# A change to a kernel

A Trainium2 kernel in raw Bass. Each change is traced through the code before it is run; then its result is given, and at the end why.

## The inputs

From the reference program:

~~~python
kernel_name = 'mk_macaron_d1_jaxref_r8_d968ab'
_drawn_inputs = setup_inputs
def setup_inputs(seed: int=0):
    np.random.seed(seed)
    _w = jnp.asarray
    def _L0_attn_setup():
        import jax, jax.numpy as jnp
        import numpy as np
        D_MODEL = 128
        N_HEADS = 4
        N_KV_HEADS = 2
        HEAD_DIM = D_MODEL // N_HEADS
        N_REP = N_HEADS // N_KV_HEADS
        EPS_RMS = 1e-06
        EPS_NORM = 1e-12
        def _rmsnorm(x, w):
            var = jnp.mean(jnp.square(x), axis=-1, keepdims=True)
            return x * jax.lax.rsqrt(var + EPS_RMS) * w
        def _l2norm(x):
            n = jnp.sqrt(jnp.sum(jnp.square(x), axis=-1, keepdims=True))
            return x / jnp.maximum(n, EPS_NORM)
        key = jax.random.key(seed)
        ks = jax.random.split(key, 8)
        B, L = (2, 512)
        s = 0.02
        return {'x': jax.random.normal(ks[0], (B, L, D_MODEL), dtype=jnp.float32), 'norm_w': jnp.ones((D_MODEL,), dtype=jnp.float32), 'Wq': jax.random.normal(ks[1], (D_MODEL, N_HEADS * HEAD_DIM), dtype=jnp.float32) * s, 'Wk': jax.random.normal(ks[2], (D_MODEL, N_KV_HEADS * HEAD_DIM), dtype=jnp.float32) * s, 'Wv': jax.random.normal(ks[3], (D_MODEL, N_KV_HEADS * HEAD_DIM), dtype=jnp.float32) * s, 'Wo': jax.random.normal(ks[4], (N_HEADS * HEAD_DIM, D_MODEL), dtype=jnp.float32) * s, 'gate': jnp.asarray(0.1, dtype=jnp.float32), 'log_temperature': jnp.asarray(np.log(10.0), dtype=jnp.float32)}
    _L0_attn_in = _L0_attn_setup()
    def _L0_ffn_setup():
        import jax, jax.numpy as jnp
        import numpy as np
        DIM = 128
        HIDDEN = 384
        SCALE = 1.0 / 127.0
        def _dequant(w_int, dtype):
            return w_int.astype(dtype) * jnp.asarray(SCALE, dtype)
        key = jax.random.key(seed)
        k_x, k_g, k_u, k_d = jax.random.split(key, 4)
        x = jax.random.normal(k_x, (4, 256, DIM), dtype=jnp.float32)
        w_gate = jax.random.randint(k_g, (HIDDEN, DIM), -127, 128, dtype=jnp.int32)
        w_up = jax.random.randint(k_u, (HIDDEN, DIM), -127, 128, dtype=jnp.int32)
        w_down = jax.random.randint(k_d, (DIM, HIDDEN), -127, 128, dtype=jnp.int32)
        return {'x': x, 'w_gate': w_gate, 'w_up': w_up, 'w_down': w_down}
    _L0_ffn_in = _L0_ffn_setup()
    _d = {'L0_attn_x': _L0_attn_in['x'], 'L0_attn_norm_w': _L0_attn_in['norm_w'], 'L0_attn_Wq': _L0_attn_in['Wq'], 'L0_attn_Wk': _L0_attn_in['Wk'], 'L0_attn_Wv': _L0_attn_in['Wv'], 'L0_attn_Wo': _L0_attn_in['Wo'], 'L0_attn_gate': _L0_attn_in['gate'], 'L0_attn_log_temperature': _L0_attn_in['log_temperature'], 'L0_ffn_w_gate': _L0_ffn_in['w_gate'], 'L0_ffn_w_up': _L0_ffn_in['w_up'], 'L0_ffn_w_down': _L0_ffn_in['w_down']}
    _x0 = _d['L0_attn_x']
    _d['L0_attn_x'] = jax.random.normal(jax.random.fold_in(jax.random.key(seed), 1), (8, 1024, 128), dtype=_x0.dtype)
    del _x0
    return _d
def setup_inputs(seed=0):
    import zlib
    import numpy as np
    out = dict(_drawn_inputs(seed))
    spreads = {'L0_attn_norm_w': (1.0, 0.6)}
    factors = {'L0_attn_Wq': 64.0, 'L0_attn_Wk': 64.0, 'L0_attn_Wv': 64.0, 'L0_attn_Wo': 64.0}
    for name, (base, spread) in spreads.items():
        noise = np.random.default_rng([zlib.crc32(name.encode()), seed]).standard_normal(out[name].shape)
        drawn = base * np.exp(spread * noise) if base else spread * noise
        out[name] = jnp.asarray(drawn.astype(out[name].dtype))
    for name, factor in factors.items():
        out[name] = (out[name] * factor).astype(out[name].dtype)
    return out
~~~

## The kernel

This version passes the check below. Parts that the changes do not touch are left out, as marked.

~~~python
import concourse.bass as bass
from concourse import mybir
from contextlib import ExitStack
dt = mybir.dt
ALU = mybir.AluOpType
ACT = mybir.ActivationFunctionType
AXX = mybir.AxisListType.X
def macaron_kernel(nc, x, norm_w, wq, wk, wv, wo, gate, log_temp, w_gate, w_up, w_down, out):
    f32, f16, bf16, i32 = dt.float32, dt.float16, dt.bfloat16, dt.int32
    P = 128
    B, L, D = x.shape
    HID = w_gate.shape[0]
    NJ = HID // P
# ... lines 14 to 17 left out
    TPC = 4
    CH = TPC * P
    NT = B * L // P
    NC = NT // TPC
# ... lines 22 to 28 left out
    ot = out.rearrange("b l d -> (b l) d").rearrange("(t p) d -> p t d", p=P)
    ctx = ExitStack()
    with ctx:
        def sb(name, shape, d=f32):
            return ctx.enter_context(nc.sbuf_tensor(name, shape, d))
        def sem(name):
            return ctx.enter_context(nc.semaphore(name))
        X = sb("X", [P, NT, D])
# ... lines 37 to 63 left out
        k_ffn = sb("k_ffn", [P, 1])
        k_lim = sb("k_lim", [P, 1])
        k_exp = sb("k_exp", [P, 1])
        k_wo = sb("k_wo", [P, 1])
        gate_t = sb("gate_t", [P, 1])
        lt_t = sb("lt_t", [P, 1])
# ... lines 70 to 76 stand in the diff
        XS = [w_words[:, i * CH:(i + 1) * CH].bitcast(f16).rearrange("p (s t n) -> p s t n", s=2, t=TPC)
              for i in range(2)]
        NW = 1
        WD = sb("WD", [P, NW, P])
        SG = sb("SG", [P, NJ, CH])
        H = [sb(f"H{i}", [P, NJ, CH]) for i in range(2)]
        CUT = CH
        HH = [sb(f"HH{i}", [P, NJ * CH - CUT], f16) for i in range(2)]
        HL = [sb(f"HL{i}", [P, NJ * CH - CUT], f16) for i in range(2)]
# ... lines 86 to 107 left out
        PVS = sb("PVS", [P, 2, CH])
        RD = sb("RD", [P, CH])
# ... lines 110 to 112 left out
        ON = sb("ON", [P, CH])
        OH = sb("OH", [P, CH], f16)
        OL = sb("OL", [P, CH], f16)
        ps = ctx.enter_context(nc.psum_tensor("ps", [P, 8, CH], f32))
        bank = [ps[:, 2 * i:2 * i + 2, :] for i in range(4)]
        G, U = ps[:, 0:NJ, :], ps[:, NJ:2 * NJ, :]
        XP = bank[3][:, 0, :]
        DN = bank[3][:, 1, :].rearrange("p (t d) -> p t d", t=TPC)
        SCORES = bank[0:2]
        PVD = bank[2][:, :, :]
# ... lines 123 to 125 left out
        loads = [(0, 1), (1, 2)] + [(c, c + 2) for c in range(2, NC, 2)]
        s_xin = [sem(f"s_xin{i}") for i in range(len(loads))]
        s_w = [sem(f"s_w{i}") for i in range(3)]
        s_lt, s_gate_in = sem("s_lt"), sem("s_gate_in")
        s_low, s_wtl = sem("s_low"), sem("s_wtl")
        (s_cast, s_wo_in, s_one, s_wready, s_wprep, s_wt, s_wpe, s_kact, s_const, s_hot) = [sem("s_" + n) for n in (
            "cast", "wo_in", "one", "wready", "wprep", "wt", "wpe", "kact", "const", "hot")]
        (s_stat, s_rstd, s_xn, s_xh, s_xl, s_gate, s_up, s_silu, s_h, s_hh, s_hl, s_dn,
         s_res, s_out, s_wd) = [sem("s_" + n) for n in (
            "stat", "rstd", "xn", "xh", "xl", "gate", "up", "silu", "h", "hh", "hl", "dn",
            "res", "out", "wd")]
        (a_stat, a_rstd, a_coef, a_xn, a_y, a_xh, a_xl, a_sq, a_ss, a_inv, a_qn, a_hi, a_h2, a_lo, a_full,
# ... lines 138 to 143 stand in the diff
        def w_part(r):
            lo, hi = w_parts[r]
            return w_bank[r].bitcast(f16).rearrange("p (j n) -> p j n", n=P)[:, 0:hi - lo, :]
        block = ctx.enter_context(nc.Block())
        def drive(eng, step, n, head, tail):
            for i in range(head):
                step(i, i)
            with eng.Fori(0, (n - head - tail) // 2) as it:
                for u in range(2):
                    step(head + u, it * 2 + (head + u))
            for i in range(n - tail, n):
# ... lines 155 to 161 stand in the diff
                    if 0 <= k + off < NC and (op, k + off) not in early:
                        op(k + off, c + off)
            def single(i):
                step(i, i)
                if i in after:
                    after[i]()
            if not loop:
                for i in range(-hi, NC - lo):
                    single(i)
                return
            for i in range(-hi, first):
                single(i)
            with eng.Fori(0, (last - first) // 2) as it:
                for u in range(2):
                    step(first + u, it * 2 + (first + u))
            for i in range(last, NC - lo):
                single(i)
        def tiles(c):
            return X[:, bass.ds(c * TPC, TPC), :] if not isinstance(c, int) else \
                X[:, c * TPC:(c + 1) * TPC, :]
        def tile(c, t):
            if isinstance(c, int):
                return X[:, c * TPC + t, :]
            return X[:, bass.ds(c * TPC + t, 1), :].rearrange("p t d -> p (t d)")
        def o_norm(e, m, first=False):
            e.wait_ge(a_pvc, 2 * m + 2)
            if not first:
                e.wait_ge(a_ol, m)
# ... lines 190 to 195 stand in the diff
            e.wait_ge(a_pvc, 2 * m + 2)
            e.wait_ge(a_ol, m)
# ... lines 198 to 205 stand in the diff
        def o_lo(e, m):
            e.wait_ge(a_oh, m + 1)
            e.tensor_tensor(OL[:, :], ON[:, :], OH[:, :], ALU.subtract).then_inc(a_ol, 1)
        def group(g):
            ph, c = divmod(g, NC)
            return [0, 1, 2, 2, 3, 4][c] if g < 6 else 2 + c // 2 if not ph else NC // 2 + 2 + c // 2
        def loaded(e, c):
            for i, (lo, hi) in enumerate(loads):
                if lo <= c < hi:
                    e.wait_ge(s_xin[i], 16)
        def hidden_16(k):
            return H[k % 2].rearrange("p j n -> p (j n)")[:, CUT:]
        def ffn_dve(e, ph, only=None, after={}, between={}):
            def stats(k, c):
                if ph == 0:
                    loaded(e, c)
                g = c + NC * ph
# ... lines 223 to 227 left out
            def aggregate(k, c):
                e.wait_ge(s_stat, 2 * (c + NC * ph) + 1)
                if ph:
                    e.wait_ge(s_rstd, 3 * group(NC))
# ... lines 232 to 234 left out
            def moments(k, c):
                stats(k, c)
                aggregate(k, c)
            def hidden(k, c):
                g = c + NC * ph
                e.wait_ge(s_silu, g + 1)
                e.wait_ge(s_up, g + 1)
                if k >= 2 or ph:
                    e.wait_ge(s_dn, g - 1)
# ... lines 244 to 257 stand in the diff
                        .then_inc(a_last, 1)
            def x_lo(k, c):
                e.wait_ge(s_xl, c)
                e.wait_ge(s_xh, c + 1)
                e.tensor_tensor(XS[k % 2][:, 1, :, :], XN[k % 2][:, :, :], XS[k % 2][:, 0, :, :],
                                ALU.subtract).then_inc(s_xl, 1)
            if only is not None:
                ops = dict(stats=stats, aggregate=aggregate, moments=moments, hidden=hidden, x_lo=x_lo)
                for name, c in only:
                    ops[name](c, c)
                return
# ... lines 269 to 275 stand in the diff
                g = c + NC * ph
                r = 3 * group(g)
# ... lines 278 to 280 left out
                if ph:
                    e.wait_ge(s_xn, NC)
                e.tensor_tensor(nb, mean, minus[:, 0:n, :], ALU.mult)
                e.tensor_tensor(rs, var, eps_ln[:, 0:n, :], ALU.add).then_inc(s_rstd, 1)
# ... lines 285 to 287 left out
                e.tensor_tensor(nb, nb, rs, ALU.mult).then_inc(s_rstd, 1)
            def rstd_first(k, c):
                rstd(k, c, 1)
            def rstd_pair(k, c):
                if not ph and c in (4, 5):
                    rstd(k, c, 1)
                elif c % 2 == 0:
                    rstd(k, c)
            def x_hi(k, c):
                g = c + NC * ph
# ... lines 298 to 300 left out
            def x_lo(k, c):
                e.wait_ge(s_xh, c + NC * ph + 1)
                if not ph and k == 2:
                    e.wait_ge(s_xl, 2)
# ... lines 305 to 319 stand in the diff
                    ops[name](c, c)
# ... lines 321 to 328 stand in the diff
                e.wait_ge(s_rstd, 3 * group(g) + 3)
                if k >= 2 or ph:
# ... lines 331 to 335 left out
            def x_hi(k, c):
                g = c + NC * ph
# ... lines 338 to 343 left out
            def silu(k, c):
                g = c + NC * ph
                e.wait_ge(s_gate, g + 1)
                if k >= 1 or ph:
# ... lines 348 to 358 stand in the diff
            if only is not None:
                ops = dict(normalise=normalise, x_hi=x_hi, silu=silu)
                for name, c in only:
                    ops[name](c, c)
# ... lines 363 to 373 stand in the diff
                    for a, (wp, xp) in enumerate(passes):
                        i = e.matmul(out[:, j, :], WT[:, wp, w * NJ + j, :], XT[k % 2][:, xp, :],
                                     start=a == 0, stop=a == len(passes) - 1)
                return i
            def gate_(k, c):
                g = c + NC * ph
# ... lines 380 to 382 left out
                if ph == 0 and k == 0:
                    e.wait_ge(s_wt, 1)
                    if low:
                        e.wait_ge(s_wtl, 3)
                if ph and k == 0:
                    e.wait_ge(a_exp, 2 * NG * B)
                products(k, 0, G).then_inc(s_gate, 1)
            def up(k, c):
                g = c + NC * ph
                if k >= 1 or ph:
                    e.wait_ge(s_h, g)
                if ph == 0 and k == 0:
                    e.wait_ge(s_wt, 2)
# ... lines 396 to 438 stand in the diff
            return i_
        groups = [(qc, i) for qc in range(QCS) for i in range(TPC * (qc + 1))]
        NG = len(groups)
        G0 = TPC
        USES = {0: [("qkv", 0, 0), ("qkv", 0, 1)], 1: [("qkv", 1, 0), ("qkv", 1, 1)],
                3: [("wo", 1)], 8: [("rows", 0)], 10: [("wo", 0)], 11: [("rows", 1)]}
        MOVED = {0: [], 1: [], 3: USES[0], 4: USES[1]}
# ... lines 446 to 450 left out
        def bank_uses(shift):
            def planned(us):
                return [v for u in us
# ... lines 454 to 459 stand in the diff
                  [(k, u) for k in range(B) for g in range(NG) for u in uses_in(k, g)]
            reads = {a_cp: 0, a_free: 0}
            USE = {}
            for n, (k, u) in enumerate(seq):
                s = a_cp if u[0] == "qkv" else a_free
                reads[s] += 1
                USE[k, u] = (n, s, reads[s])
            in_batch = [u for g in range(NG) for u in uses_in(1, g)]
            PER = {a_cp: sum(u[0] == "qkv" for u in in_batch),
                   a_free: sum(u[0] != "qkv" for u in in_batch), a_full: len(in_batch)}
            def home(n):
                return XP if n < 4 else MB[n % 2]
            def at_batch(s, k, b, v):
                return v if k is None or isinstance(b, int) else v + (b - k) * PER[s]
            def await_full(e, k, b, u):
                n = USE[k, u][0]
                e.wait_ge(a_full, at_batch(a_full, k, b, n + 1))
                return home(n)
            def await_read(e, k, b, u):
                n, s, v = USE[k, u]
                e.wait_ge(s, at_batch(s, k, b, v))
            return uses_in, await_full, await_read, seq, USE, home
# ... lines 482 to 488 stand in the diff
                n = width(g)
                G = b * NG + g
                if k * NG + g >= 1:
                    e.wait_ge(a_exp, 2 * G + hp - 1)
                if hp == 0 and i == 0:
                    e.wait_ge((d_u if shift else d_t)[qc], b * 16 + 16)
                diag = i >= TPC * qc
                for h in range(2):
                    o = SCORES[hp][:, h, 0:n]
                    i_ = e.matmul(o, QKT[k % 2][:, i // TPC, NH + hp, i % TPC * P:(i % TPC + 1) * P],
                                  QKT[k % 2][:, qc, 2 * hp + h, CH - n:CH], start=True, stop=True)
                if diag:
                    for h in range(2):
                        i_ = e.matmul(SCORES[hp][:, h, 0:P], ident16[:, :], causal[:, :], start=False,
                                      stop=True, skip_group_check=True)
                i_.then_inc(a_s, 1)
            def weigh(k, b, g):
                qc, i = groups[g]
                n = width(g)
                G = b * NG + g
                e.wait_ge(a_exp, 2 * G + 2)
                again = i == 0 and k * QCS + qc >= 1
                if again:
                    e.wait_ge(a_pvc, 2 * (b * QCS + qc) - 1)
# ... lines 513 to 517 left out
                if again:
                    e.wait_ge(a_pvc, 2 * (b * QCS + qc))
# ... lines 520 to 523 left out
                i_.then_inc(a_pv, 1)
            def use(k, b, u):
                rb = 0 if k is None else b + 1 if u[0] != "wo" else b - u[1]
                n = USE[k, u][0]
                dst = home(n)
# ... lines 529 to 532 left out
                if n >= 4:
                    pk, pu = seq[n - 2]
                    if k is None or isinstance(b, int):
                        await_read(e, pk, pk, pu)
                    else:
                        await_read(e, pk, b + (pk - k), pu)
# ... lines 539 to 558 left out
                else:
                    e.wait_ge(a_ol, rb * 2 + u[1] + 1)
                    i_ = project(e, dst)
                i_.then_inc(a_full, 1)
            if first is not None:
                use(None, None, ("qkv",) + first)
                return
            early = [u for k, u in seq if k is None and u[0] != "qkv" and u[:2] != ("m", 1)]
            late = [u for k, u in seq if k is None and u[0] != "qkv" and u not in early]
            e.wait_ge(a_cp, 4)
            e.wait_ge(s_h, NC)
            if shift:
                e.wait_ge(s_res, NC)
                for u in early:
                    use(None, None, u)
            def keep_running(n):
                for _ in range(n):
                    e.matmul(XP, ident16[:, :], WT[:, 0, 0:4, :].rearrange("p j n -> p (j n)"), start=True,
                             stop=True)
            if not shift:
# ... lines 579 to 581 left out
            if not shift:
                keep_running(5)
            def step(k, b):
                for g in range(NG):
                    if g + 1 < NG:
                        scores(k, b, g + 1, 0)
                        scores(k, b, g + 1, 1)
# ... lines 589 to 594 stand in the diff
                            use(None, None, u)
                    if k == 0 and g == 3:
                        e.wait_ge(s_res, NC)
# ... lines 598 to 603 stand in the diff
            _, await_full, await_read, _, _, _ = bank_uses(shift)
            def exps(k, b, g):
                n = width(g)
                G = b * NG + g
                for hp in range(2):
                    e.wait_ge(a_s, 2 * G + hp + 1)
                    if hp == 0 and k * NG + g >= 2:
                        e.wait_ge(a_pv, G - 1)
                    e.activation(PT[g % 2][:, 2 * hp:2 * hp + 2, 0:n], SCORES[hp][:, :, 0:n], ACT.Exp,
                                 scale=k_exp[:, 0:1]).then_inc(a_exp, 1)
            def x_hi(m, half):
# ... lines 615 to 627 left out
            def squares(kk, m, k, b, half):
                await_read(e, k, b, ("qkv", half, 1))
# ... lines 630 to 634 left out
            def stack_hi(m, half):
                e.wait_ge(a_qn, m + 1)
                if not (isinstance(m, int) and m < 2):
                    e.wait_ge((d_u if shift else d_t)[half], (m - half) * 8)
                e.activation(ST[half][:, :, :, 0, :].rearrange("p h t d -> p t h d"),
                             QN[half][:, :, :, :], ACT.Copy).then_inc(a_hi, 1)
            def pv_out(m, G, first=False):
                e.wait_ge(a_pv, G)
                if not first:
                    e.wait_ge(a_on, m)
                for i in range(2):
                    e.activation(PVS[:, i, :], PVD[:, i, :], ACT.Copy).then_inc(a_pvc, 1)
            if first is not None:
                what, half, *c = first
                if what == "v_out":
                    v_out(0, half, None, None, half, *c)
                elif what == "squares":
                    squares(0, half, None, None, half)
                else:
                    stack_hi(half, half)
# ... lines 655 to 661 stand in the diff
                    if g == 0 and k >= 1:
                        pv_out(b * 2 - 1, b * NG)
                    if g == G0 and k >= 1:
                        pv_out(b * 2, b * NG + G0)
                    if g + 1 < NG:
                        exps(k, b, g + 1)
                    elif k + 1 < B:
                        exps(k + 1, b + 1, 0)
                    if g == 2 and k >= 1:
                        o_hi(e, b * 2 - 1)
                    if g == 8:
                        o_hi(e, b * 2)
                    if k == B - 1 and g in HEAD:
                        ffn_act(e, 1, [("normalise", HEAD[g])])
                    if k == 0 and g == G0 - 1:
                        pv_out(0, G0, True)
                    if k + 1 < B:
                        if k == 0 and g == 1:
                            x_hi(3, 1)
# ... lines 681 to 684 left out
                        if g_ in (5, 6):
                            stack_hi(m0 + (g_ == 6), int(g_ == 6))
                    if k + 2 < B and g in (9, 10):
# ... lines 688 to 694 stand in the diff
                rstds_b(m, q)
            def rstds_a(m, q):
                e.wait_ge(a_stat, 2 * m + 2)
                if not (isinstance(m, int) and m < 4):
                    e.wait_ge(a_y, m - 3)
                e.tensor_tensor(rv[q], AMV[q][:, :, 1], eps_ln[:, 0, :], ALU.add).then_inc(a_coef, 1)
                e.wait_ge(a_coef, 5 * m - 9)
                e.tensor_tensor(RMS[q], rv[q], eps_rms[:, :], ALU.mult).then_inc(a_coef, 1)
                e.wait_ge(a_coef, 5 * m - 8)
                e.tensor_tensor(RMS[q], RMS[q], AMV[q][:, :, 1], ALU.add)
                e.tensor_tensor(rv[q], rv[q], nhalf[:, 0, :], ALU.pow).then_inc(a_coef, 1)
            def rstds_b(m, q):
                e.wait_ge(a_coef, 5 * m - 7)
                e.tensor_tensor(RMS[q], RMS[q], nhalf[:, 0, :], ALU.pow).then_inc(a_rstd, 1)
                e.tensor_tensor(A1[q], rv[q], one[:, :], ALU.add).then_inc(a_coef, 1)
                e.tensor_tensor(B1[q], rv[q], AMV[q][:, :, 0], ALU.mult).then_inc(a_coef, 1)
# ... lines 711 to 713 left out
            def x_lo(m, half):
# ... lines 715 to 718 left out
                e.tensor_tensor(AS[half][:, 1, :, :], AN[half][:, :, :], AS[half][:, 0, :, :],
                                ALU.subtract).then_inc(a_xl, 1)
            def stack_lo(m, half):
# ... lines 722 to 725 left out
                e.tensor_tensor(ST[half][:, NH:NQK, :, 1, :], qn[:, NH:NQK, :, :],
                                ST[half][:, NH:NQK, :, 0, :], ALU.subtract).then_inc(a_lo, 1)
# ... lines 728 to 734 left out
            def step(k, b):
                m0 = 2 * (b + 1)
                nxt = k + 1 < B
# ... lines 738 to 758 left out
        def att_dve(e, shift, first=None):
            _, await_full, await_read, _, _, _ = bank_uses(shift)
            def stats(m, c, q):
                if isinstance(m, int) and m < 4:
                    e.wait_ge(s_res, m + 1)
# ... lines 764 to 775 left out
            def normalise(m, c, q, part=(0, TPC)):
# ... lines 777 to 796 left out
            def sums(m, half):
                e.wait_ge(a_sq, m + 1)
                e.tensor_reduce(SS[half][:, :, :], SQ[:, :, :].rearrange("p t (h d) -> p t h d", d=HD),
                                AXX, ALU.add).then_inc(a_ss, 1)
                e.wait_ge(a_ss, 2 * m + 1)
                e.tensor_scalar(SS[half][:, :, :], SS[half][:, :, :], 1.0 / (QSCALE * QSCALE), k_lim[:, 0:1],
                                ALU.mult, ALU.max).then_inc(a_ss, 1)
            def root(done, n, S2, Y, T, rounds=(0, 3)):
                if rounds[0] == 0:
                    e.tensor_scalar(Y.bitcast(i32), S2.bitcast(i32), -0.5, float(0x5f3759df), ALU.mult,
                                    ALU.add).then_inc(done, 1)
                for r in range(*rounds):
                    e.wait_ge(done, n + 3 * r + 1)
                    e.scalar_tensor_tensor(T, Y, -0.5, S2, ALU.mult, ALU.mult).then_inc(done, 1)
                    e.wait_ge(done, n + 3 * r + 2)
                    e.tensor_tensor(T, T, Y, ALU.mult).then_inc(done, 1)
                    e.wait_ge(done, n + 3 * r + 3)
                    e.scalar_tensor_tensor(Y, T, 1.5, Y, ALU.add, ALU.mult).then_inc(done, 1)
# ... lines 815 to 817 left out
            def first_factors(part):
# ... lines 819 to 821 left out
                if part == 0:
                    e.wait_ge(a_stat, 4)
                    e.wait_ge(s_wtl, 3)
                    e.tensor_scalar(V1[:, 0, :, :], var, LN_EPS, None, ALU.add).then_inc(a_fac, 1)
# ... lines 826 to 836 left out
                e.tensor_tensor(B4[:, 0:2, :], Y[:, 0, :, :], mean, ALU.mult).then_inc(a_fac, 1)
# ... lines 838 to 853 left out
            def rows(m, k, b, half):
# ... lines 855 to 860 left out
                await_read(e, k, b, ("m", half, NH - 1, TPC - 1, half))
# ... lines 862 to 865 left out
                e.tensor_scalar(st[0], MN[:, :, :], -1.0, None, ALU.mult).then_inc(a_mx, 1)
# ... lines 867 to 869 left out
            def wo_out(k, b, u, c):
                src = await_full(e, k, b, u).rearrange("p (t d) -> p t d", t=TPC)
                e.scalar_tensor_tensor(tiles(c), src, k_wo[:, 0:1], tiles(c), ALU.mult, ALU.add)\
                    .then_inc(a_free, 1)
# ... lines 874 to 907 left out
            def step(k, b):
                m0 = (b + 1) * 2
                nxt = k + 1 < B
# ... lines 911 to 916 left out
                if not nxt:
                    ffn_dve(e, 1, [("moments", c) for c in range(4)])
                if later:
                    stats(m0 + 3, m0 + 3, q + 1)
                if nxt:
# ... lines 922 to 924 left out
                if k >= 1:
                    wo_out(k, b, ("wo", 1), b * 2 - 1)
                if nxt:
# ... lines 928 to 931 left out
                if nxt:
# ... lines 933 to 936 left out
                if later:
                    normalise(m0 + 2, m0 + 2, q)
                    normalise(m0 + 3, m0 + 3, q + 1)
                if nxt:
# ... lines 941 to 953 stand in the diff
        def by_heat(e, att, hot, rest=lambda: None):
            with e.If(hot < 1):
                att(e, False)
                rest()
            with e.Else():
                att(e, True)
                rest()
        def turn_ffn(e, ph, c):
            g = c + NC * ph
# ... lines 963 to 975 left out
        def turn(e, shift):
# ... lines 977 to 980 left out
            def qk(m):
                e.wait_ge(a_lo, m + 1)
                e.wait_ge(a_h2, m + 1)
                if m // QCS >= 2:
                    e.wait_ge(a_exp, (m // QCS - 1) * 2 * NG)
# ... lines 986 to 997 left out
        def _(e):
            e.dma_start(X[:, 0:TPC, :], xt[:, 0:TPC, :]).then_inc(s_xin[0], 16)
# ... lines 1000 to 1004 left out
            e.dma_start(X[:, TPC:2 * TPC, :], xt[:, TPC:2 * TPC, :]).then_inc(s_xin[1], 16)
            for c in range(NC):
                if 2 + c < len(loads):
                    lo, hi = loads[2 + c]
                    e.dma_start(X[:, lo * TPC:hi * TPC, :], xt[:, lo * TPC:hi * TPC, :])\
# ... lines 1010 to 1013 left out
            hot = is_hot(e)
            def store(c):
                e.wait_ge(s_res, NC + c + 1)
                e.dma_start(ot[:, c * TPC:(c + 1) * TPC, :], X[:, c * TPC:(c + 1) * TPC, :])\
                    .then_inc(s_out, 16)
            def finish():
# ... lines 1020 to 1028 stand in the diff
            e.memset(ident16[:, :], 0.0)
            e.memset(ident32[:, :], 0.0)
            e.memset(causal[:, :], 0.0)
# ... lines 1032 to 1047 left out
            ffn_pool(e, 0, [("rstd_first", 0), ("x_lo", 0), ("rstd_first", 1)])
            def down_weights():
                e.wait_ge(s_wtl, 3)
                e.tensor_tensor(WD[:, :, :], WT[:, 0, 2 * NJ:2 * NJ + NW, :],
                                WT[:, 1, 2 * NJ:2 * NJ + NW, :], ALU.add).then_inc(s_wd, 1)
            def first(*stages):
# ... lines 1054 to 1062 left out
        def _(e):
# ... lines 1064 to 1067 left out
            e.dma_start(qkvo[:, NQKV:], wo).then_inc(s_wo_in, 16)
            e.dma_start(lt_t[:, :], bass.AP(log_temp.tensor, 0, on_all)).then_inc(s_lt, 16)
            e.dma_start(gate_t[:, :], bass.AP(gate.tensor, 0, on_all)).then_inc(s_gate_in, 16)
            e.wait_ge(s_const, 1)
            e.activation(warm[:, :], eps_ln[:, 0, 0:1], ACT.Exp)
            ffn_act(e, 0, [("normalise", 0)])
            e.wait_ge(s_cast, 2)
            ffn_act(e, 0, [("x_hi", 0)])
# ... lines 1076 to 1078 left out
            def weights_out(r):
                e.wait_ge(s_wpe, 3 + r)
                lo, hi = w_parts[r]
                e.activation(w16[:, lo:hi, :], w_part(r), ACT.Copy).then_inc(s_wt, 1)
            weights_out(0)
            ffn_act(e, 0, [("normalise", 1), ("x_hi", 1)])
            weights_out(1)
            e.wait_ge(s_wready, 1)
            ffn_act(e, 0, [("silu", 0)])
            hot = is_hot(e)
            def first(*stages):
                return lambda: [att_act(e, False, stage) for stage in stages]
            ffn_act(e, 0, None, {13: first(("v_out", 0, 0), ("v_out", 0, 1), ("squares", 0)),
                                 14: first(("v_out", 1, 0)),
                                 15: first(("stack_hi", 0), ("v_out", 1, 1), ("squares", 1))})
            e.activation(warm[:, :], lt_t[:, :], ACT.Exp)
            att_act(e, False, ("stack_hi", 1))
            e.wait_ge(s_wready, 2)
# ... lines 1097 to 1102 stand in the diff
            n = [0]
            def link(i):
                n[0] += 1
                i.then_inc(s_one, 1)
                e.wait_ge(s_one, n[0])
            ffn_dve(e, 0, [("moments", 0)])
            def cast(lo, hi):
                return e.tensor_copy(w_flt[:, lo:hi, :], w_int[:, lo:hi, :]).then_inc(s_cast, 1)
# ... lines 1111 to 1118 left out
            link(e.tensor_scalar(qkvo[:, 0:NQKV], qkvo[:, 0:NQKV], normw[:, 0:1], None, ALU.mult))
# ... lines 1120 to 1126 left out
            ffn_dve(e, 0, [("moments", 1)])
# ... lines 1128 to 1132 left out
            e.tensor_scalar(m4[:, 3:4], m4[:, 2:3], 2.0, None, ALU.mult).then_inc(s_wprep, 1)
# ... lines 1134 to 1139 left out
            def k_values():
# ... lines 1141 to 1144 left out
                e.tensor_scalar(k_ffn[:, :], k_ffn[:, :], pw[:, 1:2], None, ALU.mult).then_inc(s_wready, 1)
# ... lines 1146 to 1159 left out
            def low_parts():
                for r in range(2, 5):
                    e.wait_ge(s_wpe, 3 + r)
                    lo, hi = w_parts[r]
                    e.tensor_copy(w16[:, lo:hi, :], w_part(r)).then_inc(s_wtl, 1)
# ... lines 1165 to 1170 left out
            def weights_low():
                e.tensor_tensor(QKVO[:, 1, :], qkvo[:, :], QKVO[:, 0, :], ALU.subtract)
                link(e.tensor_scalar(k_lim[:, :], ipw[:, 2:3], ipw[:, 2:3], None, ALU.mult))
            def weights_factors():
                e.wait_ge(s_gate_in, 16)
                e.tensor_scalar(k_wo[:, :], gate_t[:, :], pw[:, 2:3], pw[:, 3:4], ALU.mult, ALU.mult)
                e.tensor_scalar(k_lim[:, :], k_lim[:, :], (L2_MIN / QSCALE) ** 2, 1e-37, ALU.mult, ALU.max)
                e.tensor_scalar(k_exp[:, :], k_exp[:, :], 1.0 / (QSCALE * QSCALE), None, ALU.mult)\
# ... lines 1179 to 1184 left out
            def weights_and_rows():
                weights_low()
                rows("normalise", 0, (0, 2))()
            def factors_and_rows():
                weights_factors()
                rows("stats", 2)()
            ffn_dve(e, 0, None, {-3: low_parts, -2: lambda: ffn_dve(e, 0, [("hidden", 0)]), NC - 1: stage("second")},
                    {3: rows("stats", 0), 4: rows("stats", 1), 5: weights_scaled,
                     6: rows("factors", 0), 7: rows("factors", 1),
                     8: weights_and_rows, 9: rows("normalise", 0, (2, 4)),
                     10: rows("normalise", 1), 11: factors_and_rows, 12: rows("stats", 3),
                     13: stage("sums"), 14: stage("unit"), 15: stage("stack")})
# ... lines 1197 to 1206 stand in the diff
            e.wait_ge(s_const, 2)
            e.wait_ge(s_wprep, 1)
            e.matmul(bank[0][0:4, 0, 0:P], colmax[:, 0:4], ident32[:, :], is_transpose=True,
# ... lines 1210 to 1216 left out
            low = e.value_load(loflag[0:1, 0:1], min_val=0, max_val=1)
            blocks = [(s, j) for s in range(2) for j in range(3 * NJ)]
            def turn_weights(parts):
                for r in parts:
# ... lines 1221 to 1223 left out
                    elif r >= 2:
                        e.wait_ge(s_wt, r - 1)
                    dst = w_bank[r].bitcast(f16)
                    for a, (s, j) in enumerate(blocks[slice(*w_parts[r])]):
                        i = e.transpose(dst[:, a * P:(a + 1) * P], w_nat[:, s, j, :], ident16[:, :])
                    i.then_inc(s_wpe, 1)
            turn_weights((0, 1))
            hot = is_hot(e)
            def first_projection(*part):
                def project_in():
                    e.wait_ge(s_wready, 2)
                    att_pe(e, False, part)
                return project_in
            def program(has_low):
                if has_low:
                    turn_weights((2, 3, 4))
                ffn_pe(e, 0, has_low, [("gate", 0)])
                if not has_low:
                    turn_weights((2,))
                ffn_pe(e, 0, has_low, [("up", 0)])
                if not has_low:
# ... lines 1245 to 1251 stand in the diff
                program(1)
_INS = ["L0_attn_x", "L0_attn_norm_w", "L0_attn_Wq", "L0_attn_Wk", "L0_attn_Wv", "L0_attn_Wo",
        "L0_attn_gate", "L0_attn_log_temperature", "L0_ffn_w_gate", "L0_ffn_w_up", "L0_ffn_w_down"]
# ... lines 1255 to 1272 left out
~~~

## The check

Each version is built for the chip and then run in the instruction-level simulator with its race detector on. The run must end, and the outputs must be finite and agree with the reference within bounds. A version can fail by a data race, a semaphore race, a deadlock, NaN or inf, wrong values, a read of memory that it has not written, or a refusal by the build. The simulator fills memory that was never written with NaN and refuses most reads of bytes that still belong to an earlier tile.

## Change 1, to the kernel above

~~~diff
--- before.py
+++ after.py
@@ -70,7 +70,7 @@
         bns = sb("bns", [P, TPC, 6])
         MV = sb("MV", [P, NC, TPC, 2])
         RS, NB = [sb(n, [P, NC, TPC]) for n in ("RS", "NB")]
-        NE = 6
+        NE = 10
         XN = [sb(f"XN{i}", [P, TPC, P]) for i in range(2)]
         XT = [sb(f"XT{i}", [P, 2, CH], f16) for i in range(2)]
         w_words = w_int.rearrange("p j n -> p (j n)")
@@ -138,6 +138,7 @@
          a_free, a_cp, a_s, a_exp, a_pv, a_pvc, a_rd, a_on, a_oh, a_ol, a_mx, a_last) = [sem("a_" + n) for n in (
             "stat", "rstd", "coef", "xn", "y", "xh", "xl", "sq", "ss", "inv", "qn", "hi", "h2", "lo",
             "full", "free", "cp", "s", "exp", "pv", "pvc", "rd", "on", "oh", "ol", "mx", "last")]
+        s_half, s_hl_last = sem("s_half"), sem("s_hl_last")
         a_xh0, a_fac = sem("a_xh0"), sem("a_fac")
         d_f, d_x, d_t, d_u = [[sem(f"{n}{i}") for i in range(2)] for n in ("d_f", "d_x", "d_t", "d_u")]
         w16 = WT[:, :, :, :].rearrange("p s j n -> p (s j) n")
@@ -155,7 +156,7 @@
                 step(i, i)
         def pipeline(eng, ops, early=(), after={}, loop=False, end=0):
             lo, hi = min(o for o, _ in ops), max(o for o, _ in ops)
-            first, last = 2 - lo, NC - hi - 2 - end
+            first, last = 8 - lo, NC - hi - 2 - end
             first += (last - first) % 2
             def step(k, c):
                 for off, op in ops:
@@ -190,6 +191,21 @@
             e.reciprocal(RD[:, :], PVS[:, 1, :]).then_inc(a_rd, 1)
             e.wait_ge(a_rd, m + 1)
             e.tensor_tensor(ON[:, :], PVS[:, 0, :], RD[:, :], ALU.mult).then_inc(a_on, 1)
+        def last_pv_out(e):
+            e.wait_ge(a_pv, B * NG)
+            e.wait_ge(a_on, 2 * B - 1)
+            for i in range(2):
+                e.tensor_copy(PVS[:, i, :], PVD[:, i, :]).then_inc(a_pvc, 1)
+        def last_norm(e):
+            m = 2 * B - 1
+            e.wait_ge(a_rd, m + 1)
+            e.tensor_tensor(ON[:, :], PVS[:, 0, :], RD[:, :], ALU.mult).then_inc(a_on, 1)
+        def last_split(e):
+            m = 2 * B - 1
+            e.wait_ge(a_on, m + 1)
+            e.tensor_copy(OH[:, :], ON[:, :]).then_inc(a_oh, 1)
+            e.wait_ge(a_oh, m + 1)
+            e.tensor_tensor(OL[:, :], ON[:, :], OH[:, :], ALU.subtract).then_inc(a_ol, 1)
         def last_reciprocal(e, half):
             m = 2 * B - 1
             cols = slice(half * CH // 2, (half + 1) * CH // 2)
@@ -198,8 +214,6 @@
             i = e.reciprocal(RD[:, cols], PVS[:, 1, cols])
             if half:
                 i.then_inc(a_rd, 1)
-                e.wait_ge(a_rd, m + 1)
-                e.tensor_tensor(ON[:, :], PVS[:, 0, :], RD[:, :], ALU.mult).then_inc(a_on, 1)
         def o_hi(e, m):
             e.wait_ge(a_on, m + 1)
             e.activation(OH[:, :], ON[:, :], ACT.Copy).then_inc(a_oh, 1)
@@ -244,14 +258,33 @@
                 e.scalar_tensor_tensor(H[k % 2][:, :, :], SG[:, :, :], k_isilu[:, 0:1], U,
                                        ALU.mult, ALU.mult).then_inc(s_h, 1)
             def residual(k, c):
+                if ph and k in (NC - 3, NC - 2):
+                    return
+                if ph and k == NC - 1:
+                    for half in range(2):
+                        residual_of(c, DN, 2 * half, 2 * half + 2)
+                    return
+                residual_of(c, DN)
+            def residual_of(c, dn, lo=0, hi=TPC):
                 e.wait_ge(s_dn, c + NC * ph + 1)
-                e.scalar_tensor_tensor(tiles(c), DN, k_ffn[:, 0:1], tiles(c),
-                                       ALU.mult, ALU.add).then_inc(s_res, 1)
+                x_ = tiles(c)[:, lo:hi, :]
+                e.scalar_tensor_tensor(x_, dn[:, lo:hi, :], k_ffn[:, 0:1], x_, ALU.mult, ALU.add).then_inc(s_res, 1)
             def amid(k, c):
                 if k in between:
                     between[k]()
+            def last_h_hi(k, c):
+                if ph and k == NC - 2:
+                    e.wait_ge(s_h, c + NC * ph + 1)
+                    e.tensor_copy(HH[k % 2][:, :], hidden_16(k)).then_inc(s_hh, 1)
+            def last_h_lo(k, c):
+                if ph and k == NC - 1:
+                    residual_of(c - 2, DN)
+                    e.wait_ge(s_hh, c + NC * ph + 1)
+                    e.tensor_tensor(HL[k % 2][:, :], hidden_16(k), HH[k % 2][:, :], ALU.subtract)\
+                        .then_inc(s_hl_last, 1)
+                    residual_of(c - 1, XP.rearrange("p (t d) -> p t d", t=TPC))
             def last_wo_out(k, c):
-                if ph and k == 1:
+                if ph and k == 8:
                     e.wait_ge(a_last, 1)
                     e.scalar_tensor_tensor(tiles(2 * B - 1), XP.rearrange("p (t d) -> p t d", t=TPC),
                                            k_wo[:, 0:1], tiles(2 * B - 1), ALU.mult, ALU.add)\
@@ -269,7 +302,7 @@
             early = [(op, c) for c in range(NE if ph else 4)
                      for op in (stats, aggregate)]
             early += [(hidden, 0)]
-            pipeline(e, [(0, hidden), (0, amid), (6, stats), (0, last_wo_out), (-1, residual), (6, aggregate)],
+            pipeline(e, [(0, hidden), (0, last_h_hi), (0, amid), (6, stats), (0, last_wo_out), (-1, residual), (6, aggregate), (0, last_h_lo)],
                      early, after)
         def ffn_pool(e, ph, only=None, after={}, between={}):
             def rstd(k, c, n=2):
@@ -305,15 +338,14 @@
                 e.tensor_tensor(XS[k % 2][:, 1, :, :], XN[k % 2][:, :, :], XS[k % 2][:, 0, :, :],
                                 ALU.subtract).then_inc(s_xl, 1)
             def h_lo(k, c):
+                if ph and k == NC - 1:
+                    return
                 e.wait_ge(s_hh, c + NC * ph + 1)
                 e.tensor_tensor(HL[k % 2][:, :], hidden_16(k), HH[k % 2][:, :], ALU.subtract)\
                     .then_inc(s_hl, 1)
             def amid(k, c):
                 if k in between:
                     between[k]()
-            def last_o_lo(k, c):
-                if ph and k == 1:
-                    o_lo(e, 2 * B - 1)
             if only is not None:
                 ops = dict(rstd=rstd, rstd_first=rstd_first, x_hi=x_hi, x_lo=x_lo)
                 for name, c in only:
@@ -321,8 +353,8 @@
                 return
             early = [(rstd_pair, 0), (x_lo, 0), (x_lo, 1)]
             if ph:
-                early = [(rstd_pair, c) for c in range(NE)] + [(x_lo, c) for c in range(3)]
-            pipeline(e, [(0, last_o_lo), (3, x_lo), (0, amid), (0, h_lo), (5, rstd_pair)], early, after)
+                early = [(rstd_pair, c) for c in range(6)] + [(x_lo, c) for c in range(3)]
+            pipeline(e, [(3, x_lo), (0, amid), (0, h_lo), (5, rstd_pair)], early, after)
         def ffn_act(e, ph, only=None, between={}):
             def normalise(k, c):
                 g = c + NC * ph
@@ -348,11 +380,10 @@
                     e.wait_ge(s_h, g)
                 e.activation(SG[:, :, :], G, ACT.Silu, scale=k_silu[:, 0:1]).then_inc(s_silu, 1)
             def h_hi(k, c):
+                if ph and k == NC - 2:
+                    return
                 e.wait_ge(s_h, c + NC * ph + 1)
                 e.activation(HH[k % 2][:, :], hidden_16(k), ACT.Copy).then_inc(s_hh, 1)
-            def last_o_hi(k, c):
-                if ph and k == 1:
-                    o_hi(e, 2 * B - 1)
             def amid(k, c):
                 if k in between:
                     between[k]()
@@ -363,11 +394,11 @@
                 return
             early = [(normalise, 0), (normalise, 1), (x_hi, 0), (x_hi, 1), (silu, 0)]
             if ph:
-                early += [(normalise, 2), (normalise, 3), (x_hi, 2)]
-            pipeline(e, [(0, silu), (0, last_o_hi), (3, normalise), (3, x_hi), (0, amid),
+                early += [(normalise, 2), (x_hi, 2)]
+            pipeline(e, [(0, silu), (3, normalise), (3, x_hi), (0, amid),
                          (0, h_hi)],
                      early)
-        def ffn_pe(e, ph, low, only=None, after={}):
+        def ffn_pe(e, ph, low, only=None, after={}, banks_read=None):
             def products(k, w, out):
                 passes = [(0, 0), (0, 1)] + [(1, 0)] * low
                 for j in range(NJ):
@@ -396,43 +427,60 @@
                 if ph and k == 0:
                     e.wait_ge(a_pvc, 4 * B)
                 products(k, 1, U).then_inc(s_up, 1)
+                if ph and k == NC - 1:
+                    down_of(k - 2, c - 2)
             def down(k, c):
+                if not (ph and k == NC - 3):
+                    down_of(k, c)
+            def down_of(k, c):
                 g = c + NC * ph
                 e.wait_ge(s_h, g + 1)
-                if k >= 1 or ph:
+                if ph and k == 0:
+                    banks_read()
+                if ph and k == NC - 2:
+                    e.wait_ge(a_last, 2)
+                elif ph and k == NC - 1:
+                    e.wait_ge(s_res, g - 1)
+                elif k >= 1 or ph:
                     e.wait_ge(s_res, g)
+                dn = XP.rearrange("p (t d) -> p t d", t=TPC) if ph and k == NC - 2 else DN
                 if ph == 0 and k == 0:
                     e.wait_ge(s_wtl, 1)
                     e.wait_ge(s_wd, 1)
                 full = [(t, j) for j in range(NW) for t in range(TPC) if j * CH + t * P < CUT]
                 split = [(t, j) for j in range(NJ) for t in range(TPC) if j * CH + t * P >= CUT]
                 for n, (t, j) in enumerate(full):
-                    e.matmul(DN[:, t, :], H[k % 2][:, j, t * P:(t + 1) * P], WD[:, j, :],
+                    e.matmul(dn[:, t, :], H[k % 2][:, j, t * P:(t + 1) * P], WD[:, j, :],
                              start=n == 0, stop=False, skip_group_check=True)
                 for hp, wp in [(0, 0), (0, 1)][:1 + low] + [(1, 0)]:
-                    if hp:
+                    if hp and ph and k == NC - 1:
+                        e.wait_ge(s_hl_last, 1)
+                    elif hp:
                         e.wait_ge(s_hl, g + 1)
                     elif not wp:
                         e.wait_ge(s_hh, g + 1)
                     for t, j in split:
                         o = j * CH + t * P - CUT
-                        i = e.matmul(DN[:, t, :], (HH, HL)[hp][k % 2][:, o:o + P],
+                        i = e.matmul(dn[:, t, :], (HH, HL)[hp][k % 2][:, o:o + P],
                                      WT[:, wp, 2 * NJ + j, :], start=False, stop=hp == 1,
                                      skip_group_check=True)
                 i.then_inc(s_dn, 1)
             def last_wo(k, c):
-                if ph and k == 1:
-                    e.wait_ge(a_ol, 2 * B)
-                    project(e, XP).then_inc(a_last, 1)
+                if ph and 4 <= k < 8:
+                    if k == 4:
+                        e.wait_ge(a_ol, 2 * B)
+                    i = project(e, XP, (k - 4,))
+                    if k == 7:
+                        i.then_inc(a_last, 1)
             if only is not None:
                 ops = dict(gate=gate_, up=up)
                 for name, c in only:
                     ops[name](c, c)
                 return
-            early = [] if ph else [(gate_, 0), (up, 0)]
+            early = [(gate_, 0)] if ph else [(gate_, 0), (up, 0)]
             pipeline(e, [(1, gate_), (-1, down), (0, last_wo), (1, up)], early, after, True, 0 if ph else 2)
-        def project(e, dst):
-            for t in range(TPC):
+        def project(e, dst, ts=range(TPC)):
+            for t in ts:
                 for a, (o_, wp) in enumerate([(OH, 0), (OL, 0), (OH, 1)]):
                     i_ = e.matmul(dst[:, t * P:(t + 1) * P], o_[:, t * P:(t + 1) * P],
                                   QKVO[:, wp, NQKV:], start=a == 0, stop=a == 2)
@@ -454,6 +502,8 @@
                         for v in ([u] if u[0] != "rows" else row_uses(u[1]) if shift else [])]
             def uses_in(k, g):
                 us = MOVED.get(g, USES.get(g, [])) if k == 0 else USES.get(g, [])
+                if k == B - 1 and g >= NG - 2:
+                    us = USES[10] if g == NG - 1 else []
                 return planned([u for u in us if not (u[0] != "wo" and k == B - 1)
                                 and not (u == ("wo", 1) and k == 0)])
             seq = [(None, u) for u in planned(FIRST) + planned(LATE)] + \
@@ -482,7 +532,7 @@
         def width(g):
             qc, i = groups[g]
             return CH - max(0, i - TPC * qc) * P
-        def att_pe(e, shift, first=None):
+        def att_pe(e, shift, first=None, head=None):
             uses_in, _, await_read, seq, USE, home = bank_uses(shift)
             def scores(k, b, g, hp):
                 qc, i = groups[g]
@@ -589,6 +639,8 @@
                     elif k + 1 < B:
                         scores(k + 1, b + 1, 0, 0)
                         scores(k + 1, b + 1, 0, 1)
+                    else:
+                        head()
                     weigh(k, b, g)
                     if k == 0 and g == 0:
                         for u in late:
@@ -598,6 +650,8 @@
                     for u in uses_in(k, g):
                         use(k, b, u)
             drive(e, step, B, 1, 3)
+        def projections_read(e, shift):
+            await_read = bank_uses(shift)[2]
             for i in (1, 0):
                 await_read(e, B - 1, B - 1, ("wo", i))
         def att_act(e, shift, first=None):
@@ -655,7 +709,7 @@
                 return
             x_hi(2, 0)
             exps(0, 0, 0)
-            HEAD = {5: 0, 6: 1, 8: 2, 10: 3}
+            HEAD = {5: 0, 6: 1, 8: 2}
             def step(k, b):
                 m0 = 2 * (b + 1)
                 for g in range(NG):
@@ -688,7 +742,6 @@
                         x_hi(m0 + 2 + (g == 10), int(g == 10))
             drive(e, step, B, 1, 3)
             e.activation(warm[:, :], lt_t[:, :], ACT.Silu)
-            pv_out(B * 2 - 1, B * NG)
         def att_pool(e, first=None):
             def rstds(m, q):
                 rstds_a(m, q)
@@ -941,13 +994,16 @@
                     rows(m0, k, b, 0)
                 if not nxt:
                     ffn_dve(e, 1, [("moments", c) for c in range(4, NE)])
-                wo_out(k, b, ("wo", 0), b * 2)
+                if nxt:
+                    wo_out(k, b, ("wo", 0), b * 2)
                 if later:
                     add_norm(m0 + 2, m0 + 2, q)
                     add_norm(m0 + 3, m0 + 3, q + 1)
                 if nxt:
                     rows(m0 + 1, k, b, 1)
             drive(e, step, B, 1, 3)
+            last_pv_out(e)
+            wo_out(B - 1, B - 1, ("wo", 0), 2 * B - 2)
         def is_hot(e):
             e.wait_ge(s_hot, 1)
             return e.value_load(hotflag[0:1, 0:1], min_val=0, max_val=1)
@@ -1020,9 +1076,12 @@
                 for c in range(NC + 4):
                     if c < NC:
                         turn_ffn(e, 1, c)
-                    if c >= 4:
+                    if 4 <= c < NC + 3:
                         store(c - 4)
+                e.wait_ge(s_res, 2 * NC + 1)
+                e.dma_start(ot[:, NT - 2:NT, :], X[:, NT - 2:NT, :]).then_inc(s_out, 16)
                 e.wait_ge(s_out, NC * 16)
+                e.wait_ge(s_half, 16)
             by_heat(e, turn, hot, finish)
         @block.gpsimd
         def _(e):
@@ -1097,6 +1156,8 @@
             def finish():
                 ffn_act(e, 1, [("silu", 0)])
                 ffn_act(e, 1)
+                e.wait_ge(s_res, 2 * NC)
+                e.dma_start(ot[:, NT - 4:NT - 2, :], X[:, NT - 4:NT - 2, :]).then_inc(s_half, 16)
             by_heat(e, att_act, hot, finish)
         @block.vector
         def _(e):
@@ -1197,10 +1258,10 @@
             stage("third")()
             hot = is_hot(e)
             def finish():
+                ffn_dve(e, 1, [("hidden", 0)])
                 last_reciprocal(e, 0)
-                ffn_dve(e, 1, [("hidden", 0)])
-                last_reciprocal(e, 1)
-                ffn_dve(e, 1)
+                ffn_dve(e, 1, None, {}, {1: lambda: last_reciprocal(e, 1), 2: lambda: last_norm(e),
+                                            3: lambda: last_split(e)})
             by_heat(e, att_dve, hot, finish)
         @block.tensor
         def _(e):
@@ -1245,7 +1306,12 @@
                     turn_weights((3, 4))
                 ffn_pe(e, 0, has_low, None, {11: first_projection(0, 0), 12: first_projection(0, 1),
                                              13: first_projection(1, 0), 14: first_projection(1, 1)})
-                by_heat(e, att_pe, hot, lambda: ffn_pe(e, 1, has_low))
+                def head():
+                    ffn_pe(e, 1, has_low, [("gate", 0)])
+                def attention(e_, shift):
+                    att_pe(e_, shift, None, head)
+                    ffn_pe(e_, 1, has_low, None, {}, lambda: projections_read(e_, shift))
+                by_heat(e, attention, hot)
             with e.If(low < 1):
                 program(0)
             with e.Else():
~~~

### Trace

1. Hunks, in order.
   - `NE` 6→10: number of phase-1 chunks whose stats run early on Vector.
   - New semaphores `s_half`, `s_hl_last`.
   - `pipeline`: `first = 8 - lo`.
   - New `last_pv_out`, `last_norm`, `last_split` (PVS, ON, OH, OL; a_pvc, a_on, a_oh, a_ol). `last_reciprocal` loses its norm.
   - `ffn_dve`: delayed residuals, `last_h_hi`, `last_h_lo`, and `last_wo_out` at k=8.
   - Pool: no `h_lo` at k=15, no `last_o_lo`, six early rstds.
   - Scalar: no `h_hi` at k=14, no `last_o_hi`, normalise(3) leaves the early list.
   - PE: `down_of`, XP as a second down bank, projection spread over k=4..7, gate(0) through `head`.
   - wo 0 moves to g=11 in the last batch. Scalar's final `pv_out` goes.
   - Output of the last chunk splits into two DMAs. `finish` on Vector is reordered.

2. Constants: NT=64, NC=16, NJ=3, NG=12, B=8, QCS=2. PE phase 1: lo=-1, hi=1, so first=9, last=13; the loop covers steps 9..12 in two trips. Special chunk numbers: last_wo k=4..7 is in the static head. up(15) is in step 14, down(14) in 15 and down(15) in 16, all in the static tail. Loop trips trace k=9,10, giving down k=8,9 and up k=10,11, none special. Phase 0: last=11, first=9, one trip; the `after` keys 11..14 stay in the tail. No special case falls into a loop.

3. Does gate(0), now before weigh(95), deadlock or hit live score banks? `gate_` waits `a_exp, 2 * NG * B` = 192. Scalar issues exps(7,7,11) at g=10, needing scores PE issued at g=10 and `a_pv` ≥ 94, which weigh(93) gives. Both precede `head()`. G is banks 0..2, PVD is banks 4,5, so weigh(95) writes elsewhere. XT[0] needs normalise, x_hi, x_lo of chunk 0 and SP's turn. Chunk 0's moments come in Vector's last step, before `last_pv_out`. The exact waits of `turn_ffn` are left out; no printed chain goes back to a_pv 96.

4. up(0) writes banks 3..5. It waits `a_pvc, 4 * B` = 32. The last two increments are now Vector's `last_pv_out`, which waits a_pv 96 (weigh(95)). PE issues weigh(95) and use wo 0 first; wo 0 needs a_ol 15, belonging to m=14. Vector waits a_on 15, also m=14. No cycle. Two engines increment a_pvc, but a_on ≥ 15 implies Scalar's pv_out(14) finished, so no wait can be met by the wrong increment.

5. OH, OL, ON overwrites for m=15. `last_reciprocal` waits a_ol 15, so o_hi(14) and o_lo(14) have read ON. PE's wo 0 projection reads OH and OL; Vector's `wo_out(B - 1, ..., 2 * B - 2)` goes through `await_full` on that projection, before `finish`. `last_split` at step 3 therefore follows it. Its a_on and a_oh waits reach 16 only through Vector's own increments, since a_ol ≥ 15 already implies 15. The copy is SBUF to SBUF, legal on Vector.

6. XP: `banks_read` in down_of(0) waits a_free for both last projections. last_wo(4) comes later in PE order, waits a_ol 16 from step 3, and its fourth part at k=7 gives a_last 1. Each t group finishes its three matmuls before the next start, so clearing has_written in the bank harms no open sum (the Trainium skill's PSUM page puts the clear at bank × quadrant). last_wo_out at Vector step 8 gives a_last 2; down(14) waits for 2. stats(15) is at step 9, after the X write. Same-engine read after write would need a completion wait; the head of `stats` is left out, and aggregate(14), later than last_wo_out on this queue, increments s_stat.

7. Can s_hh be met by the wrong engine? Scalar counts 0..13 and 15, Vector counts 14. down(13) waits 30. Vector's increment for 14 follows hidden(14), which waits s_silu 31. Scalar issues silu(14) in step 14, after h_hi(13) in step 13; its queue is strict FIFO per the Trainium skill's TensorE page. So 30 is reached by h_hi(13) first. Scalar's h_hi(15) waits s_h 32, whose hidden(15) follows last_h_hi(14) on Vector. Ordered both ways.

8. HH[0] overwrite at k=14: hidden(14) waits s_dn 29, so down(12) is finished, itself after Pool's h_lo(12) via s_hl. HL[1] at k=15: `residual_of(c - 2, DN)` waits s_dn 30, down(13) finished. Pool's final s_hl is 31, which down(14) needs; down(15) uses s_hl_last. Counts agree.

9. Tail, by hand. PE step 14: gate(15), up(15) waiting s_h 31, then down_of(13) waiting s_res 29; residual(12) at Vector step 13 gives 29. Vector step 15: hidden(15) waits s_up 32 and s_dn 30, both available. Then residual_of(13) gives s_res 30, HL[1] gives s_hl_last, residual_of(14) waits s_dn 31. PE step 15 down(14) needs s_hh 31 and s_hl 31, both independent of step 15. PE step 16 down(15) waits s_res 30, so DN has been read. Vector step 16 adds two halves. No cycle; every DN or XP overwrite follows its reader.

10. s_res total: 16 + 13 + 1 + 1 + 2 = 33. store(14) waits 31, Scalar's half DMA 32 for tiles 60,61, SP's last 33 for tiles 62,63. s_out: 15 + 1 = 16 transfers, 256, matching `NC * 16`; s_half is awaited too. All rows are stored once.

11. Moved uses: for k=7, g=10 gives none and g=11 gives wo 0, still last in `seq`, so homes and a_free counts keep their values; PER comes from k=1. Early moments 4..9 touch chunks finished in batch 4 or before. Pool's early rstds stay 0..5; rstd_pair(6) at step 1 finds its stats done. normalise(3) now runs in Scalar's step 0 just before x_hi(3), still in order. Silu(0) may write SG while weigh(95) reads PT; SG has its own allocation in the printed lines, while PT's declaration is left out.

12. Weighing: no printed line gives a certain or possible fault. The riskiest new access is Vector's write of HH[0] with its s_hh increment at k=14, closed by hidden(14)'s `e.wait_ge(s_silu, g + 1)` together with the s_dn wait. Residual doubt rests on unseen uses of `NE` and unseen aliases. The forecast is a pass.

Verdict before the run: it passes the check (chance of passing: 77 in 100).

### Result

The version passed the check. It also gave the right result on a Trainium2 chip.

## Why change 1 passed

A near version failed with a semaphore race:

~~~text
SemaphoreRace: DVE (I-5141) increments semaphore 136:s_hl from 31 to 32 and is not ordered after PE (I-10334)'s wait for it >= 31, which can be met by Pool (I-1113) (incremented it to 31) and also by this update: on hardware the wait may pass after either.
~~~

From that version to this one:

~~~diff
--- before.py
+++ after.py
@@ -139,5 +139,5 @@
             "stat", "rstd", "coef", "xn", "y", "xh", "xl", "sq", "ss", "inv", "qn", "hi", "h2", "lo",
             "full", "free", "cp", "s", "exp", "pv", "pvc", "rd", "on", "oh", "ol", "mx", "last")]
-        s_half = sem("s_half")
+        s_half, s_hl_last = sem("s_half"), sem("s_hl_last")
         a_xh0, a_fac = sem("a_xh0"), sem("a_fac")
         d_f, d_x, d_t, d_u = [[sem(f"{n}{i}") for i in range(2)] for n in ("d_f", "d_x", "d_t", "d_u")]
@@ -282,5 +282,5 @@
                     e.wait_ge(s_hh, c + NC * ph + 1)
                     e.tensor_tensor(HL[k % 2][:, :], hidden_16(k), HH[k % 2][:, :], ALU.subtract)\
-                        .then_inc(s_hl, 1)
+                        .then_inc(s_hl_last, 1)
                     residual_of(c - 1, XP.rearrange("p (t d) -> p t d", t=TPC))
             def last_wo_out(k, c):
@@ -454,5 +454,7 @@
                              start=n == 0, stop=False, skip_group_check=True)
                 for hp, wp in [(0, 0), (0, 1)][:1 + low] + [(1, 0)]:
-                    if hp:
+                    if hp and ph and k == NC - 1:
+                        e.wait_ge(s_hl_last, 1)
+                    elif hp:
                         e.wait_ge(s_hl, g + 1)
                     elif not wp:
~~~

The easiest place to break was the low half of the hidden state. Pool's `h_lo` still makes chunks 0 to 14 of phase 1, but Vector's `last_h_lo` makes chunk 15. `last_h_lo` waits for s_dn 30 (in `residual_of(c - 2, DN)`) and s_hh 32. Neither is ordered after Pool's `h_lo(14)` or PE's wait for it.

In the near version both engines incremented `s_hl`. PE's `down(14)` waits 31, meant for 16 phase-0 increments plus Pool's fifteen. Pool's thirtieth plus Vector's one would also make 31, so PE could read `HL[0]` before Pool had written it. The message names this: DVE (I-5141) is not ordered after PE (I-10334)'s wait for >= 31, which Pool (I-1113) is meant to meet. The near version on a chip: not run.

Here Vector increments `s_hl_last`, and PE takes `if hp and ph and k == NC - 1: e.wait_ge(s_hl_last, 1)`. `s_hl` is then Pool's alone.

The rule, from the message, is that an update which could also meet a wait must be ordered after it, or after the increments that the wait counts. `s_hh` still has two incrementers, but there `hidden(14)` waits s_silu 31, behind Scalar's `h_hi(13)`, and Scalar's `h_hi(15)` waits s_h 32, behind Vector's `last_h_hi(14)`, so its increments come in a fixed order.

The trace in hindsight. A statement is false by the printed code. Step 11 says that chunks 4 to 9 are finished in batch 4 or before, but chunk 9's residual is added by `wo_out(k, b, ("wo", 1), b * 2 - 1)` at b = 5. The conclusion stands, since those moments run in the last batch, b = 7. Step 8 touches the deciding place: it recounts s_hl to 31 and notes that `down(15)` uses s_hl_last, but closes with "Counts agree" and never asks whether a Vector increment could have stood in for Pool's. Step 7 asks that question properly for s_hh, with the right numbers 30, 31 and 32. Step 12 names s_hh and `HH[0]` as the riskiest access, while the near version broke on s_hl. Steps 3 and 6 rest partly on left-out lines (`turn_ffn`, the head of `stats`), and step 11 leaves PT's declaration open. The simulator pass shows no race or cycle reported there, and the chip run gave the right result.

To carry over. When a change moves the last item of a counted stage to another engine, check for each wait below the final count whether the new engine's increment can arrive before the old engine's; unless another wait orders them, a semaphore of its own keeps the count meaningful.
